# A change to a kernel

A Trainium2 kernel in raw Bass. Each change is traced through the code before it is run; then its result is given, and at the end why.

## The inputs

The reference program's inputs, by name, type and shape:

~~~text
L0_attn_x: float32 [2, 1024, 128]
L0_attn_Wq: float32 [128, 128]
L0_attn_bq: float32 [128]
L0_attn_Wk: float32 [128, 128]
L0_attn_bk: float32 [128]
L0_attn_Wv: float32 [128, 128]
L0_attn_bv: float32 [128]
L0_attn_Wo: float32 [128, 128]
L0_attn_bo: float32 [128]
L0_ffn_Wr: float32 [8, 128]
L0_ffn_br: float32 [8]
L0_ffn_W1: float32 [8, 512, 128]
L0_ffn_b1: float32 [8, 512]
L0_ffn_W2: float32 [8, 128, 512]
L0_ffn_b2: float32 [8, 128]
L1_attn_Wq: float32 [128, 128]
L1_attn_bq: float32 [128]
L1_attn_Wk: float32 [128, 128]
L1_attn_bk: float32 [128]
L1_attn_Wv: float32 [128, 128]
L1_attn_bv: float32 [128]
L1_attn_Wo: float32 [128, 128]
L1_attn_bo: float32 [128]
L1_ffn_Wg: float32 [128, 8]
L1_ffn_W1: float32 [8, 128, 512]
L1_ffn_b1: float32 [8, 512]
L1_ffn_W2: float32 [8, 512, 128]
L1_ffn_b2: float32 [8, 128]
L1_ffn_Ws1: float32 [128, 512]
L1_ffn_bs1: float32 [512]
L1_ffn_Ws2: float32 [512, 128]
L1_ffn_bs2: float32 [128]
~~~

## The kernel

This version passes the check below. Parts that the changes do not touch are left out, as marked.

~~~python
import numpy as np
import concourse.bass as bass
from concourse import mybir
FP32 = mybir.dt.float32
BF16 = mybir.dt.bfloat16
ALU = mybir.AluOpType
ACT = mybir.ActivationFunctionType
AX = mybir.AxisListType
ENG = mybir.EngineType
P = 128
B, S, D = 2, 1024, 128
T = B * S
NT = T // P
TPB = S // P
BANK = 512
NC = T // BANK
CPB = NC // B
F, E = 512, 8
FJ = F // P
H, HD = 16, 8
NEG = 10000.0
EPS = 1e-5
TOPK_EPS = 1e-9
SHARED = 0.1
UNDERFLOW = 105.0
MAX_BLOCKS = 48
GROUP = BANK // P
SLOT = 16
QUADS = 4
MAX_AT, BIAS_AT = HD, HD + 1
GROUPS = [(half, parity) for half in range(2) for parity in range(2)]
NEAR = [2, 2, 3, 3]
NEAR_KEYS = max(NEAR) * P
V_HEAD = 16
V_TILE = H * V_HEAD + V_HEAD
N_EXPS = 3
N_SQUARES = 4
ROUTED_AHEAD = 4
ROUNDING = 1.02
def slope(h):
    return 1.0 / 2.0 ** (h / H)
def head_at(half, quad, parity):
    return 8 * half + 4 * parity + quad
def blocks_of(L):
    return (L + 1) * NT + E - 1
def groups_of(L):
    n = blocks_of(L)
    return [range(g, min(g + GROUP, n)) for g in range(0, n, GROUP)]
class Signal:
    def __init__(self, nc, name, step=1):
        self.sem = nc.alloc_semaphore(name)
        self.n = 0
        self.base = 0
        self.step = step
    def by(self, instruction):
        self.n += self.step
        instruction.then_inc(self.sem, self.step)
        return self.n
    def at(self, k):
        return self.base + k * self.step
class Arm:
    def __init__(self, general):
        self.general = general
        self.near = [TPB] * 4 if general else NEAR
        self.keys = S if general else NEAR_KEYS
        self.searched = TPB if general else 1
    def key_tiles(self, i):
        return TPB
    def search_steps(self, b):
        steps = []
        for c in range(b * CPB, (b + 1) * CPB):
            for t in range(4 * c, 4 * c + 4):
                steps += [("tile", t, piece) for piece in range(self.searched)]
                if t == 4 * c + 1 and c > b * CPB:
                    steps.append(("place", c - 1, 0))
        return steps + [("place", (b + 1) * CPB - 1, 0)]
    def steps(self, b):
        return [(4 * c + g, c, g, j, self.near[g])
                for c in range(b * CPB, (b + 1) * CPB) for g in range(4) for j in range(self.near[g])]
def build(nc, a, out):
    tensor, scalar, vector, gpsimd, sync = nc.tensor, nc.scalar, nc.vector, nc.gpsimd, nc.sync
    def sb(name, shape, dt=FP32):
        return nc.alloc_sbuf_tensor(name, shape, dt)
# ... lines 84 to 128 left out
    before = sb("before", [P, P], BF16)
# ... lines 130 to 141 left out
    routed_x = [nc.dram_tensor(f"routed_x{L}", [blocks_of(L) * P, D], FP32).ap() for L in range(2)]
    routed_y = [nc.dram_tensor(f"routed_y{L}", [blocks_of(L) * P, D], FP32).ap() for L in range(2)]
# ... lines 144 to 161 left out
    SHARE = 10496
    share = sb("share", [P, SHARE])
    def view(at, shape):
        n = int(np.prod(shape))
        assert at + n <= SHARE
        names = "abc"[:len(shape)]
        return share[:, at:at + n].rearrange(f"p ({' '.join(names)}) -> p {' '.join(names)}", **dict(zip(names, shape)))
# ... lines 169 to 176 left out
    kp_general = w2_all[:, :, :, :].rearrange("p e j d -> p (e j d)").rearrange("p (h q k) -> p h q k", h=2, q=2)
    va_general = w1_all[:, :, :].rearrange("p e f -> p (e f)")[:, 0:TPB * V_TILE].rearrange("p (t c) -> p t c", c=V_TILE)
    picked1 = attn
    head_out = xnT[:, :].rearrange("p (t d) -> p t d", d=D)
    l0_cols = sb("l0_cols", [P, 3, NT])
    neg_max, row_sum, inv_sum = (l0_cols[:, n, :] for n in range(3))
    recips = sb("recips", [P, 2, NT])
    psum = nc.alloc_psum_tensor("psum", [P, 8 * BANK], FP32)
    banks = [psum[:, n * BANK:(n + 1) * BANK] for n in range(8)]
    pairs = [psum[:, n * BANK:(n + 2) * BANK] for n in (2, 4, 0)]
    turned = psum[:, 6 * BANK:8 * BANK]
    def sig(name):
        return Signal(nc, name)
    def dma(name):
        return Signal(nc, name, 16)
    eps_made, ident_made, const_made, mask_made, zeros_made, counting_made, ones_made, pads_made = map(sig, (
        "eps_made", "ident_made", "const_made", "mask_made", "zeros_made", "counting_made", "ones_made", "pads_made"))
    x_in = [dma(f"x_in{c}") for c in range(NC)]
    ids_in, biases_in, guard_in, shared_in, stored_out = map(dma, ("ids_in", "biases_in", "guard_in", "shared_in", "stored_out"))
    weights_in = [dma(f"weights_in{L}") for L in range(2)]
    experts_in = [dma(f"experts_in{L}") for L in range(2)]
    zeroed = [dma(f"zeroed{L}") for L in range(2)]
    scattered = [dma(f"scattered{L}") for L in range(2)]
    rows_in = [dma(f"rows_in{i}") for i in range(2)]
    y_stored = [dma(f"y_stored{i}") for i in range(2)]
    picked = [dma(f"picked{i}") for i in range(6)]
    dve_step, act_step, pool_step = sig("dve_step"), sig("act_step"), sig("pool_step")
    moments, std_made, normed, flipped, xnT_made = map(sig, ("moments", "std_made", "normed", "flipped", "xnT_made"))
    bq0_ready, bq1_ready = sig("bq0_ready"), sig("bq1_ready")
    qk_multiplied, qk_made, v_multiplied, v_made = map(sig, ("qk_multiplied", "qk_made", "v_multiplied", "v_made"))
    scored, max_made, exped, probs_flipped, probsT_made, valued, y_made, attn_multiplied, attn_read, attn_made = map(sig, (
        "scored", "max_made", "exped", "probs_flipped", "probsT_made", "valued", "y_made", "attn_multiplied",
        "attn_read", "attn_made"))
    routed, logits_made, centred, exped_logits, counted, counts_read, placed, named = map(sig, (
        "routed", "logits_made", "centred", "exped_logits", "counted", "counts_read", "placed", "named"))
    rows_flipped, rowsT_made, w1_made, up_done, hidden_made, down_done, y_read = map(sig, (
        "rows_flipped", "rowsT_made", "w1_made", "up_done", "hidden_made", "down_done", "y_read"))
    tanh_made, combined, gated, x_made = map(sig, ("tanh_made", "combined", "gated", "x_made"))
    proj_done, proj_read = sig("proj_done"), sig("proj_read")
    squared, summed, norms_read, norms_flipped, flag_made = map(sig, (
        "squared", "summed", "norms_read", "norms_flipped", "flag_made"))
    v1_multiplied, v1_made = sig("v1_multiplied"), sig("v1_made")
    searched, found_read, rows_placed = map(sig, ("searched", "found_read", "rows_placed"))
    shared_up, shared_hidden, shared_down, shared_read = map(sig, ("shared_up", "shared_hidden", "shared_down", "shared_read"))
    s_done, p_made, pv_done, heads_read, merged_made, projected = map(sig, (
        "s_done", "p_made", "pv_done", "heads_read", "merged_made", "projected"))
    every = [eps_made, ident_made, const_made, mask_made, zeros_made, counting_made, ones_made, pads_made, ids_in, biases_in,
             guard_in, shared_in, stored_out, dve_step, act_step, pool_step, moments, std_made, normed, flipped,
             xnT_made, bq0_ready, bq1_ready, qk_multiplied, qk_made, v_multiplied, v_made, scored, max_made, exped,
             probs_flipped, probsT_made, valued, y_made, attn_multiplied, attn_read, attn_made, routed, logits_made,
             centred, exped_logits, counted, counts_read, placed, named, rows_flipped, rowsT_made, w1_made, up_done,
             hidden_made, down_done, y_read, tanh_made, gated, x_made, proj_done, proj_read, squared, summed,
             norms_read, norms_flipped, flag_made, v1_multiplied, v1_made, searched, found_read, rows_placed, combined,
             shared_up, shared_hidden, shared_down, shared_read, s_done, p_made, pv_done, heads_read, merged_made,
             projected]
    every += x_in + weights_in + experts_in + zeroed + scattered + rows_in + y_stored + picked
    N_WEIGHTS = [10, 15]
    def part(c):
        return slice(4 * c, 4 * c + 4)
    def cols(c):
        return slice(c * BANK, (c + 1) * BANK)
    def over_experts(col):
        return col[:, :].unsqueeze(2).to_broadcast([P, NT, E])
    def bias_of(L, i):
        return bvo[:, L, i, :].unsqueeze(1).to_broadcast([P, 4, D])
    blocks_before = [0, blocks_of(0)]
    groups_before = [0, len(groups_of(0))]
    loads_before = [[0, 0], [len(groups_of(0)[i::2]) for i in range(2)]]
    def projections(b):
        c0, c1 = b * CPB, b * CPB + 1
        return [("q", c0, 0), ("q", c0, 1), ("q", c1, 0), ("q", c1, 1), ("near", b, 0), ("near", b, 1), ("all", c1, 0), ("all", c0, 0)]
    def projections_general():
        return [("q", c, half) for c in range(NC) for half in range(2)]
    def keys_of(A, b):
        if A.general:
            return kp_general, va_general
        return kp[:, b, :, :, :], va[:, b * max(NEAR):(b + 1) * max(NEAR), :]
    def ring_bank(n):
        return banks[2 + n % 3]
    def pool_scatter(L):
        gpsimd.wait_ge(placed.sem, placed.at(1 + 2 * L))
        for k in range(L + 1):
            for t in range(NT):
                scattered[L].by(gpsimd.indirect_dma_start(
                    out=routed_x[L][:, :], out_offset=bass.IndirectOffsetOnAxis(ap=slots_u[k][:, t:t + 1], axis=0),
                    in_=xn[:, t, :], in_offset=None))
    def pool_gather(L, k, b, target, signal):
        for t in range(b * TPB, (b + 1) * TPB):
            signal.by(gpsimd.indirect_dma_start(
                out=target[:, t, :], out_offset=None, in_=routed_y[L][:, :],
                in_offset=bass.IndirectOffsetOnAxis(ap=slots_u[k][:, t:t + 1], axis=0)))
    def pool(A):
        eps_made.by(gpsimd.memset(eps[:, :], EPS))
        t = pool_step.by(gpsimd.memset(ident[:, :], 0.0))
        gpsimd.wait_ge(pool_step.sem, t)
        ident_made.by(gpsimd.affine_select(
            out=ident[:, :], in_=ident[:, :], compare_op=ALU.not_equal, fill=1.0, base=0,
            pattern=[[-1, P]], channel_multiplier=1))
        zeros_made.by(gpsimd.memset(zeros[:, :], 0.0))
        t = pool_step.by(gpsimd.memset(mask[:, :], 0.0))
        gpsimd.wait_ge(pool_step.sem, t)
        mask_made.by(gpsimd.affine_select(
            out=mask[:, :], in_=mask[:, :], compare_op=ALU.is_ge, fill=-NEG, base=0,
            pattern=[[-1, P]], channel_multiplier=1))
        ones_made.by(gpsimd.memset(ones_f[:, :], 1.0))
        ones_made.by(gpsimd.memset(ones_b[:, :], 1.0))
        t = pool_step.by(gpsimd.memset(before[:, :], 1.0))
        gpsimd.wait_ge(pool_step.sem, t)
        t = pool_step.by(gpsimd.affine_select(
            out=before[:, :], in_=before[:, :], compare_op=ALU.is_gt, fill=0.0, base=0,
            pattern=[[1, P]], channel_multiplier=-1))
        gpsimd.wait_ge(pool_step.sem, t)
        counting_made.by(gpsimd.tensor_scalar(before[:, :], before[:, :], -1.0, None, ALU.add))
        for e in range(E):
            const_made.by(gpsimd.memset(first_rank[:, e:e + 1], float(E - e)))
        counting_made.by(gpsimd.memset(by_expert[:, :, :], 0.0))
        pads_made.by(gpsimd.memset(max_rows[:, :, :, :], 0.0))
        if not A.general:
            t = pool_step.by(gpsimd.memset(va[:, :, :], 0.0))
            gpsimd.wait_ge(pool_step.sem, t)
            pads_made.by(gpsimd.memset(
                va[:, :, 0:H * V_HEAD].rearrange("p t (h c) -> p t h c", c=V_HEAD)[:, :, :, HD:HD + 1], 1.0))
        gpsimd.wait_ge(normed.sem, normed.at(NC))
        gpsimd.wait_ge(zeroed[0].sem, zeroed[0].at(len(groups_of(0))))
        pool_scatter(0)
        gpsimd.wait_ge(xnT_made.sem, xnT_made.at(NC))
        gpsimd.wait_ge(scattered[0].sem, scattered[0].at(NT))
        for i in range(2):
            gpsimd.wait_ge(y_stored[i].sem, y_stored[i].at(loads_before[1][i]))
        for b in range(B):
            pool_gather(0, 0, b, xn, picked[b])
        gpsimd.wait_ge(normed.sem, normed.at(2 * NC))
        gpsimd.wait_ge(zeroed[1].sem, zeroed[1].at(len(groups_of(1))))
        pool_scatter(1)
        if not A.general:
            gpsimd.wait_ge(flag_made.sem, flag_made.at(1))
        yield
        if A.general:
            t = pool_step.by(gpsimd.memset(va_general[:, :, :], 0.0))
            gpsimd.wait_ge(pool_step.sem, t)
            t = pads_made.by(gpsimd.memset(
                va_general[:, :, 0:H * V_HEAD].rearrange("p t (h c) -> p t h c", c=V_HEAD)[:, :, :, HD:HD + 1], 1.0))
            gpsimd.wait_ge(pads_made.sem, t)
        gpsimd.wait_ge(scattered[1].sem, scattered[1].at(2 * NT))
        for i in range(2):
            gpsimd.wait_ge(y_stored[i].sem, y_stored[i].at(loads_before[1][i] + len(groups_of(1)[i::2])))
        for b in range(B):
            for k in range(2):
                pool_gather(1, k, b, (picked1, xn)[k], picked[2 + 2 * b + k])
        if A.general:
            yield
            for _ in range(2 * B - 1):
                yield
    def sp_weights0():
        ld = weights_in[0]
        for i, name in enumerate(("Wq", "Wk", "Wv", "Wo")):
            ld.by(sync.dma_start(wqkvo0[:, i, :], a[f"L0_attn_{name}"]))
        for i, name in enumerate(("bv", "bo")):
            ld.by(sync.dma_start(bvo[:, 0, i, :], a[f"L0_attn_{name}"].partition_broadcast(P)))
        ld.by(sync.dma_start(router_w[:, 0, :], a["L0_router"]))
        ld.by(sync.dma_start(router_b[:, :], a["L0_ffn_br"].partition_broadcast(P)))
        ld.by(sync.dma_start(b1[:, 0, 0:E, :], a["L0_b1"]))
        ld.by(sync.dma_start(b2_rows[0], a["L0_b2"].partition_broadcast(P).rearrange("p (e d) -> p e d", d=D)))
    def sp_weights1():
        ld = weights_in[1]
        ld.by(sync.dma_start(wq1[:, :, :], a["L1_Wq_slots"]))
        ld.by(sync.dma_start(wk1[:, :, :], a["L1_Wk_slots"]))
# ... lines 344 to 349 left out
        ld.by(sync.dma_start(key_rhs[:, :], a["key_rhs"]))
        for i, name in enumerate(("bv", "bo")):
            ld.by(sync.dma_start(bvo[:, 1, i, :], a[f"L1_attn_{name}"].partition_broadcast(P)))
        ld.by(sync.dma_start(router_w[:, 1, :], a["L1_router"]))
        ld.by(sync.dma_start(b1[:, 1, :, :], a["L1_b1"]))
        ld.by(sync.dma_start(shared_b2[:, :], a["L1_ffn_bs2"].partition_broadcast(P)))
        ld.by(sync.dma_start(limits[:, :], a["limits"]))
    def sp_experts(L):
        experts_in[L].by(sync.dma_start(w1_all[:, :, :], a[f"L{L}_W1"].rearrange("e d f -> d e f")))
        experts_in[L].by(sync.dma_start(w2_all[:, :, :, :].rearrange("p e j d -> p (e j) d"),
                                        a[f"L{L}_W2"].rearrange("e (j p) d -> p (e j) d", p=P)))
    def sp_zero(L):
        for group in groups_of(L):
            m = len(group)
            zeroed[L].by(sync.dma_start(
                routed_x[L][group[0] * P:(group[0] + m) * P, :].rearrange("(k p) d -> p k d", p=P),
                zeros[:, :].unsqueeze(1).to_broadcast([P, m, D])))
    def sp_routed(L):
        groups = groups_of(L)
        g0 = groups_before[L]
        def load_rows(g):
            if g0 + g >= 2:
                sync.wait_ge(rows_flipped.sem, rows_flipped.at(g0 + g - 1 if g >= 2 else g0))
            b0, m = groups[g][0], len(groups[g])
            rows_in[g % 2].by(sync.dma_start(
                rows[:, g % 2, 0:m, :], routed_x[L][b0 * P:(b0 + m) * P, :].rearrange("(k p) d -> p k d", p=P)))
        sync.wait_ge(scattered[L].sem, scattered[L].at(NT * (L + 1)))
        load_rows(0)
        load_rows(1)
        for g in range(len(groups)):
            if g + 2 < len(groups):
                load_rows(g + 2)
            b0, m = groups[g][0], len(groups[g])
            sync.wait_ge(y_read.sem, y_read.at(blocks_before[L] + groups[g][-1] + 1))
            y_stored[g % 2].by(sync.dma_start(
                routed_y[L][b0 * P:(b0 + m) * P, :].rearrange("(k p) d -> p k d", p=P), y_rows[:, g % 2, 0:m, :]))
    def sp(A):
        ids_in.by(sync.dma_start(ids[:, :, :], a["ids"]))
        x_dram = a["L0_attn_x"].rearrange("b (t p) d -> p (b t) d", p=P)
        for c in range(NC):
            x_in[c].by(sync.dma_start(x[:, part(c), :], x_dram[:, part(c), :]))
            if c == 0:
                for i, name in enumerate(("bq", "bk")):
                    biases_in.by(sync.dma_start(bqk0[:, i:i + 1], a[f"L0_attn_{name}"].rearrange("(p o) -> p o", o=1)))
        sp_weights0()
        sp_experts(0)
        sync.wait_ge(zeros_made.sem, zeros_made.at(1))
# ... lines 397 to 418 left out
    def pe_flip_xn(c, bank):
        for k in range(4):
            last = tensor.transpose(bank[:, k * P:(k + 1) * P], xn[:, 4 * c + k, :], ident[:, :])
        flipped.by(last)
    def pe_logits(L, c, bank):
        for t in range(4 * c, 4 * c + 4):
            last = tensor.matmul(bank[:, t * E:(t + 1) * E], xnT[:, t * P:(t + 1) * P], router_w[:, L, :],
                                 start=True, stop=True)
        routed.by(last)
    def pe_counts(L, bank):
        n = E * NT
        flat = chosen[:, :, :].rearrange("p e t -> p (e t)")
        tensor.wait_ge(counting_made.sem, counting_made.at(2))
        tensor.wait_ge(ones_made.sem, ones_made.at(2))
        tensor.wait_ge(centred.sem, centred.at(L + 1))
        tensor.matmul(bank[:, 0:n], before[:, :], flat, start=True, stop=True)
        counted.by(tensor.matmul(bank[:, n:2 * n], ones_b[:, :], flat, start=True, stop=True))
    def pe_routed(L):
# ... lines 437 to 439 left out
        def flip_rows(g):
            tensor.wait_ge(rows_in[g % 2].sem, rows_in[g % 2].at(loads_before[L][g % 2] + g // 2 + 1))
            if g >= 2:
                tensor.wait_ge(rowsT_made.sem, rowsT_made.at(g0 + g - 1))
            for k in range(len(groups[g])):
                last = tensor.transpose(banks[g % 2][:, k * P:(k + 1) * P], rows[:, g % 2, k, :], ident[:, :])
            rows_flipped.by(last)
        def up(b):
            g, k = divmod(b, GROUP)
            value[b] = nc.values_load(block_expert[L][0:1, b:b + 1], engines=[ENG.PE], min_val=0, max_val=E - 1)
            if k == 0:
                tensor.wait_ge(rowsT_made.sem, rowsT_made.at(g0 + g + 1))
            if b >= 2:
                tensor.wait_ge(hidden_made.sem, hidden_made.at(b0 + b - 1))
            tensor.wait_ge(w1_made.sem, w1_made.at(b0 + b + 1))
            for j in range(FJ):
                last = tensor.matmul(banks[2 + b % 2][:, j * P:(j + 1) * P], w1_block[:, b % 2, j * P:(j + 1) * P],
                                     rowsT[:, g % 2, k * P:(k + 1) * P], start=True, stop=True)
            up_done.by(last)
        def down(b):
            if b >= 4:
                tensor.wait_ge(y_read.sem, y_read.at(b0 + b - 3))
            tensor.wait_ge(hidden_made.sem, hidden_made.at(b0 + b + 1))
            for j in range(FJ):
                last = tensor.matmul(banks[4 + b % 4][:, 0:D], hidden[:, b % 3, j, :],
                                     w2_all[:, bass.ds(value[b], 1), j, :].rearrange("p o d -> p (o d)"),
                                     start=(j == 0), stop=(j == FJ - 1))
            down_done.by(last)
        tensor.wait_ge(named.sem, named.at(L + 1))
        tensor.wait_ge(experts_in[L].sem, experts_in[L].at(2))
        flip_rows(0)
        up(0)
# ... lines 472 to 478 left out
    def pe_l0_attention(A, b, beside):
        first = b * TPB
        def score(t):
            if t >= first + 2:
                tensor.wait_ge(exped.sem, exped.at(t - 1))
            w = A.key_tiles(t - first) * P
            for at in range(0, w, BANK):
                m = min(BANK, w - at)
                last = tensor.matmul(pairs[t % 2][:, at:at + m], qT[:, t * P:(t + 1) * P],
                                     kT[:, b * S + at:b * S + at + m], start=True, stop=True)
            scored.by(last)
        def flip_probs(t):
            if t > first:
                tensor.wait_ge(probsT_made.sem, probsT_made.at(t))
            tensor.wait_ge(exped.sem, exped.at(t + 1))
            for j in range(A.key_tiles(t - first)):
                last = tensor.transpose(turned[:, j * P:(j + 1) * P], probs[:, t % 2, j * P:(j + 1) * P], ident[:, :])
            probs_flipped.by(last)
        def value(t):
            n = A.key_tiles(t - first)
            if t > first:
                tensor.wait_ge(y_made.sem, y_made.at(t))
            tensor.wait_ge(probsT_made.sem, probsT_made.at(t + 1))
            for j in range(n):
                last = tensor.matmul(banks[0][:, 0:P], v[:, b * TPB + j, :], probsT[:, t % 2, j * P:(j + 1) * P],
                                     start=(j == 0), stop=(j == n - 1))
            valued.by(last)
        def project(t):
            if t > first:
                tensor.wait_ge(attn_read.sem, attn_read.at(t))
            tensor.wait_ge(y_made.sem, y_made.at(t + 1))
            attn_multiplied.by(tensor.matmul(banks[1][:, 0:D], yT[:, t % 2, :], wqkvo0[:, 3, :], start=True, stop=True))
        score(first)
        score(first + 1)
        for t in range(first, first + TPB):
            flip_probs(t)
            if t + 2 < first + TPB:
                score(t + 2)
            for step in beside.get(t - first, ()):
# ... lines 518 to 521 left out
    def pe_l0_last(b):
        t = (b + 1) * TPB - 1
        tensor.wait_ge(attn_read.sem, attn_read.at(t))
        tensor.wait_ge(y_made.sem, y_made.at(t + 1))
        attn_multiplied.by(tensor.matmul(banks[1][:, 0:D], yT[:, t % 2, :], wqkvo0[:, 3, :], start=True, stop=True))
    def pe_projections(A, jobs, n0, b):
# ... lines 528 to 543 left out
        def window(c):
            return slice(48 - 16 * c, 48 - 16 * c + 64)
        for k, (kind, c, half) in enumerate(jobs):
            n = n0 + k
            bank = ring_bank(n)
# ... lines 549 to 568 left out
    def sums_behind(b, k):
        return 6 * b + max(0, min(4, k - 1))
    def piece_of(A, b, piece):
        if A.general:
            return piece * BANK, BANK
        return S - NEAR_KEYS, NEAR_KEYS
    def pe_near(A, bank, b, half, k0, w):
        tensor.matmul(bank[:, 0:w], wk1[:, half, :], xnT[:, b * S + k0:b * S + k0 + w], start=True, stop=False)
        proj_done.by(tensor.matmul(bank[:, 0:w], key_lhs[:, half, :], key_rhs[:, k0:k0 + w], start=False, stop=True))
    def pe_values1(t0, n, bank):
        for k in range(n):
            last = tensor.matmul(bank[:, k * D:(k + 1) * D], xnT[:, (t0 + k) * P:(t0 + k + 1) * P], wv1[:, :],
                                 start=True, stop=True)
        v1_multiplied.by(last)
    def pe_search(A, b, step, taken):
        kind, at, piece = step
# ... lines 585 to 599 left out
        keys, _ = keys_of(A, b)
# ... lines 601 to 610 left out
    def pe_shared_up(n):
        c, j = divmod(n, FJ)
        if n > 0:
            tensor.wait_ge(shared_hidden.sem, shared_hidden.at(n))
        shared_up.by(tensor.matmul(banks[6], shared_w1[:, j * P:(j + 1) * P], xnT[:, cols(c)], start=True, stop=True))
    def pe_shared_down(n):
        c, k = divmod(n, 4)
        if k == 0:
            if c > 0:
                tensor.wait_ge(shared_read.sem, shared_read.at(c))
            tensor.wait_ge(shared_hidden.sem, shared_hidden.at(FJ * c + FJ))
        for j in range(FJ):
            last = tensor.matmul(banks[7][:, k * D:(k + 1) * D], hT[:, c % 2, j, k * P:(k + 1) * P], shared_w2[:, j, :],
                                 start=(j == 0), stop=(j == FJ - 1))
        if k == 3:
            shared_down.by(last)
# ... lines 627 to 647 left out
    def pe_heads(A, batches):
# ... lines 649 to 651 left out
        def take():
            n = ring[0]
            ring[0] += 1
            if n >= 2:
                tensor.wait_ge(heads_read.sem, heads_read.at(n - 1))
            return banks[6 + n % 2]
# ... lines 658 to 671 left out
        def project(c):
            bank = take()
            tensor.wait_ge(merged_made.sem, merged_made.at(c + 1))
            for k in range(4):
                last = tensor.matmul(bank[:, k * D:(k + 1) * D], mergedT[:, c % 2, k * P:(k + 1) * P], wo1[:, :],
                                     start=True, stop=True)
            projected.by(last)
# ... lines 679 to 696 left out
        scores(s0, steps[0])
        for s, step in enumerate(steps):
            if s + 1 < len(steps):
                scores(s0 + s + 1, steps[s + 1])
            multiply(s0 + s, step)
        project((batches[-1] + 1) * CPB - 1)
    def steps_before(A, b):
        return b * len(A.steps(0))
    def search_taken(A, b):
        return b * sum(2 if s[0] == "tile" else 1 for s in A.search_steps(0))
    def pe(A):
        tensor.wait_ge(ident_made.sem, ident_made.at(1))
# ... lines 709 to 721 left out
        for c in range(NC):
# ... lines 723 to 726 left out
            if c == 1:
                tensor.wait_ge(weights_in[0].sem, weights_in[0].at(N_WEIGHTS[0]))
            if c > 0:
                project0(c - 1)
# ... lines 731 to 738 left out
        def free_of_counts():
            tensor.wait_ge(logits_made.sem, logits_made.at(1))
            tensor.wait_ge(counts_read.sem, counts_read.at(1))
        pe_l0_attention(A, 0, {0: [free_of_counts]})
        pe_l0_last(0)
        tensor.wait_ge(attn_read.sem, attn_read.at(TPB))
        tensor.wait_ge(probsT_made.sem, probsT_made.at(TPB))
        pe_routed(0)
        tensor.wait_ge(hidden_made.sem, hidden_made.at(blocks_of(0)))
        tensor.wait_ge(y_read.sem, y_read.at(blocks_of(0)))
        def flips(*chunks):
            for c in chunks:
                tensor.wait_ge(normed.sem, normed.at(NC + c + 1))
                pe_flip_xn(c, banks[2 + c])
        pe_l0_attention(A, 1, {TPB - 1: [lambda: flips(0, 1)]})
        tensor.wait_ge(weights_in[1].sem, weights_in[1].at(N_WEIGHTS[1]))
        tensor.wait_ge(guard_in.sem, guard_in.at(1))
        tensor.wait_ge(probsT_made.sem, probsT_made.at(NT))
# ... lines 757 to 778 left out
        for _ in jobs:
# ... lines 780 to 782 left out
        else:
            pe_values1(TPB - max(NEAR), max(NEAR), banks[6])
            jobs = pe_projections(A, projections(1), 8, 1)
        for _ in range(4):
# ... lines 787 to 789 left out
        for _ in jobs:
            pass
        if not A.general:
            tensor.wait_ge(v1_made.sem, v1_made.at(1))
            pe_values1(2 * TPB - max(NEAR), max(NEAR), banks[6])
        tensor.wait_ge(logits_made.sem, logits_made.at(2))
        tensor.wait_ge(counts_read.sem, counts_read.at(2))
# ... lines 797 to 810 left out
        for b in range(B):
# ... lines 812 to 817 left out
            for piece in range(2):
                if piece == 1 or b > 0:
                    tensor.wait_ge(v1_made.sem, v1_made.at(2 * b + piece))
                pe_values1(b * TPB + 4 * piece, 4, banks[6])
            tensor.wait_ge(proj_read.sem, proj_read.at(2 * NC + 4 * (b + 1)))
            tensor.wait_ge(v1_made.sem, v1_made.at(2 * b + 2))
# ... lines 824 to 831 left out
    def act_root(i, c):
        scalar.wait_ge(moments.sem, moments.at(i + 1))
        std_made.by(scalar.activation(std[:, part(c)], mv[:, part(c), 1], ACT.Sqrt, bias=eps[:, 0:1]))
    def act_copy_xnT(i, c, bank):
        scalar.wait_ge(flipped.sem, flipped.at(i + 1))
        xnT_made.by(scalar.activation(xnT[:, cols(c)], bank, ACT.Copy))
    def act_routed(L, func):
        b0 = blocks_before[L]
        scalar.wait_ge(weights_in[L].sem, weights_in[L].at(N_WEIGHTS[L]))
        scalar.wait_ge(named.sem, named.at(L + 1))
        for b in range(blocks_of(L)):
# ... lines 843 to 850 left out
    def act_l0_attention(A, b, beside):
        first = b * TPB
        def exp(t):
            w = A.key_tiles(t - first) * P
            if t >= 2:
                scalar.wait_ge(probs_flipped.sem, probs_flipped.at(t - 1))
            scalar.wait_ge(max_made.sem, max_made.at(t + 1))
            exped.by(scalar.activation(probs[:, t % 2, 0:w], pairs[t % 2][:, 0:w], ACT.Exp,
                                       bias=neg_max[:, t:t + 1], accum_out=row_sum[:, t:t + 1]))
        exp(first)
        for t in range(first, first + TPB):
            w = A.key_tiles(t - first) * P
            if t >= 2:
                scalar.wait_ge(valued.sem, valued.at(t - 1))
            scalar.wait_ge(probs_flipped.sem, probs_flipped.at(t + 1))
            probsT_made.by(scalar.activation(probsT[:, t % 2, 0:w], turned[:, 0:w], ACT.Copy))
            if t + 1 < first + TPB:
                exp(t + 1)
            for step in beside.get(t - first, ()):
                step()
            if t >= 2:
                scalar.wait_ge(attn_multiplied.sem, attn_multiplied.at(t - 1))
            scalar.wait_ge(valued.sem, valued.at(t + 1))
            y_made.by(scalar.activation(yT[:, t % 2, :], banks[0][:, 0:P], ACT.Copy))
    def act_tanh0(c):
        scalar.wait_ge(picked[c // 2].sem, picked[c // 2].at(TPB))
        tanh_made.by(scalar.activation(ffn[:, part(c), :], xn[:, part(c), :], ACT.Tanh, scale=0.5))
    def act_projections(A, jobs, n0, i0):
        i = i0
        for k, (kind, c, half) in enumerate(jobs):
            n = n0 + k
            bank = ring_bank(n)
            scalar.wait_ge(proj_done.sem, proj_done.at(n + 1))
            if kind == "near":
                act_near(A, c, half, 0, bank)
            elif kind == "q":
                t = proj_read.by(scalar.activation(qp[:, half, cols(c)], bank, ACT.Identity, bias=bq1_made[:, half:half + 1],
                                                   scale=HD ** -0.5))
                if A.general:
                    yield
                    continue
                if i >= N_SQUARES:
                    scalar.wait_ge(summed.sem, summed.at(i - N_SQUARES + 1))
                scalar.wait_ge(proj_read.sem, t)
                squared.by(scalar.activation(squares[:, i % N_SQUARES, :], qp[:, half, cols(c)], ACT.Square))
                i += 1
            else:
                b = c // CPB
                if c % CPB == CPB - 1:
                    t = act_step.by(scalar.mul(last_key[:, b:b + 1], bank[:, BANK - 1:BANK], -1.0))
                    scalar.wait_ge(act_step.sem, t)
                if i >= N_SQUARES:
                    scalar.wait_ge(summed.sem, summed.at(i - N_SQUARES + 1))
                proj_read.by(scalar.activation(squares[:, i % N_SQUARES, :], bank, ACT.Square, bias=last_key[:, b:b + 1]))
                i += 1
            yield
    def act_near(A, b, half, piece, bank):
        keys, _ = keys_of(A, b)
        k0, w = piece_of(A, b, piece)
        at = k0 - (S - A.keys)
        scalar.activation(keys[:, half, 0, at:at + w], bank[:, 0:w], ACT.Copy, scale=slot_cols[:, 0:1])
        proj_read.by(scalar.activation(keys[:, half, 1, at:at + w], bank[:, 0:w], ACT.Copy, scale=slot_cols[:, 1:2]))
    def act_shared_up(n):
        c, j = divmod(n, FJ)
        if j == 0 and c >= 2:
            scalar.wait_ge(shared_down.sem, shared_down.at(c - 1))
        scalar.wait_ge(shared_up.sem, shared_up.at(n + 1))
        shared_hidden.by(scalar.activation(hT[:, c % 2, j, :], banks[6], ACT.Silu, bias=b1[:, 1, E, j:j + 1]))
    def act_heads(A, batches, beside):
        s0 = steps_before(A, batches[0])
        for s in range(sum(len(A.steps(b)) for b in batches)):
            n = s0 + s
            for half in range(2):
# ... lines 924 to 932 left out
    def act(A):
# ... lines 934 to 936 left out
        def project0(c):
            for i in range(2):
                scalar.wait_ge(qk_multiplied.sem, qk_multiplied.at(2 * c + i + 1))
                bank = banks[2 + 2 * (c % 2) + i]
                if i == 0:
                    qk_made.by(scalar.activation(qT[:, cols(c)], bank, ACT.Relu, bias=bq0_scaled[:, 0:1], scale=float(D) ** -0.5))
                else:
                    qk_made.by(scalar.activation(kT[:, cols(c)], bank, ACT.Relu, bias=bqk0[:, 1:2]))
# ... lines 945 to 957 left out
        def copies(*chunks):
            for c in chunks:
                act_copy_xnT(NC + c, c, banks[2 + c])
        act_l0_attention(A, 1, {
            3: [lambda: act_tanh0(0), lambda: act_tanh0(1)],
            5: [lambda: act_root(NC, 0), lambda: act_root(NC + 1, 1), lambda: act_tanh0(2), lambda: act_tanh0(3)],
            7: [lambda: scalar.wait_ge(weights_in[1].sem, weights_in[1].at(N_WEIGHTS[1])), lambda: copies(0, 1)],
        })
        act_root(NC + 2, 2)
# ... lines 967 to 981 left out
        for _ in jobs:
# ... lines 983 to 987 left out
        for _ in jobs:
# ... lines 989 to 1000 left out
        def gate(c):
            scalar.wait_ge(combined.sem, combined.at(c + 1))
            tanh_made.by(scalar.activation(picked1[:, part(c), :], ffn[:, part(c), :], ACT.Tanh, scale=0.5))
# ... lines 1004 to 1021 left out
    def dve_moments(c):
        for t in range(4 * c, 4 * c + 4):
            last = dve_step.by(vector.bn_stats(stats[:, t, :], x[:, t, :]))
        vector.wait_ge(dve_step.sem, last)
        for t in range(4 * c, 4 * c + 4):
            last = vector.bn_aggr(mv[:, t, :], stats[:, t, :])
        moments.by(last)
    def dve_normalise(i, c):
        vector.wait_ge(std_made.sem, std_made.at(i + 1))
        last = dve_step.by(vector.reciprocal(rstd[:, part(c)], std[:, part(c)]))
        vector.wait_ge(dve_step.sem, last)
        for t in range(4 * c, 4 * c + 4):
            last = vector.tensor_scalar(xn[:, t, :], x[:, t, :], mv[:, t, 0:1], rstd[:, t:t + 1], ALU.subtract, ALU.mult)
        normed.by(last)
# ... lines 1036 to 1049 left out
    def dve_dispatch(L, bank):
# ... lines 1051 to 1085 left out
        last = dve_step.by(vector.tensor_tensor(
            place[:, :, :], place[:, :, :], base[:, 0:E].unsqueeze(2).to_broadcast([P, E, NT]), ALU.add))
        for k, o in enumerate(as_et):
            yield
            vector.wait_ge(dve_step.sem, last)
# ... lines 1091 to 1104 left out
    def dve_route_top_one():
        vector.wait_ge(const_made.sem, const_made.at(E))
        vector.wait_ge(ones_made.sem, ones_made.at(2))
        vector.wait_ge(counting_made.sem, counting_made.at(2))
        vector.wait_ge(routed.sem, routed.at(NC))
        flat = banks[0][:, 0:NT * E].rearrange("p (t e) -> p t e", e=E)
        t = logits_made.by(vector.tensor_tensor(
            logits[:, :, :], flat, router_b[:, :].unsqueeze(1).to_broadcast([P, NT, E]), ALU.add))
        yield
        vector.wait_ge(logits_made.sem, t)
        yield from dve_one_hot(logits, hot[0], top1)
        yield from dve_dispatch(0, banks[1])
# ... lines 1117 to 1143 left out
    def dve_routed(L):
# ... lines 1145 to 1147 left out
        def copy_rowsT(g):
            m = len(groups[g]) * P
            if g >= 2:
                vector.wait_ge(up_done.sem, up_done.at(b0 + groups[g - 2][-1] + 1))
            vector.wait_ge(rows_flipped.sem, rows_flipped.at(g0 + g + 1))
            rowsT_made.by(vector.tensor_copy(rowsT[:, g % 2, 0:m], banks[g % 2][:, 0:m]))
        def fetch_w1(b):
            value[b] = nc.values_load(block_expert[L][0:1, b:b + 1], engines=[ENG.DVE], min_val=0, max_val=E - 1)
            if b >= 2:
                vector.wait_ge(up_done.sem, up_done.at(b0 + b - 1))
            w1_made.by(vector.tensor_copy(
                w1_block[:, b % 2, :], w1_all[:, bass.ds(value[b], 1), :].rearrange("p o f -> p (o f)")))
        vector.wait_ge(experts_in[L].sem, experts_in[L].at(2))
        if L == 1:
            vector.wait_ge(shared_in.sem, shared_in.at(3))
# ... lines 1163 to 1166 left out
        for b in range(n_blocks):
# ... lines 1168 to 1172 left out
            if k == 0 and g >= 2:
                vector.wait_ge(y_stored[g % 2].sem, y_stored[g % 2].at(loads_before[L][g % 2] + g // 2))
            vector.wait_ge(down_done.sem, down_done.at(b0 + b + 1))
            y_read.by(vector.tensor_tensor(
                y_rows[:, g % 2, k, :], banks[4 + b % 4][:, 0:D],
                b2_rows[L][:, bass.ds(value[b], 1), :].rearrange("p o d -> p (o d)"), ALU.add))
    def dve_gate0(c):
        vector.wait_ge(attn_made.sem, attn_made.at(4 * c + 4))
        vector.wait_ge(tanh_made.sem, tanh_made.at(c + 1))
        last = dve_step.by(vector.scalar_tensor_tensor(
            out=ffn[:, part(c), :], in0=ffn[:, part(c), :], scalar=1.0, in1=xn[:, part(c), :], op0=ALU.add, op1=ALU.mult))
        vector.wait_ge(dve_step.sem, last)
        last = dve_step.by(vector.scalar_tensor_tensor(
            out=ffn[:, part(c), :], in0=ffn[:, part(c), :], scalar=0.5, in1=attn[:, part(c), :], op0=ALU.mult, op1=ALU.mult))
        vector.wait_ge(dve_step.sem, last)
        t = x_made.by(vector.tensor_tensor(x[:, part(c), :], x[:, part(c), :], ffn[:, part(c), :], ALU.add))
        vector.wait_ge(x_made.sem, t)
    def dve_gate1(c):
        vector.wait_ge(tanh_made.sem, tanh_made.at(NC + c + 1))
        last = dve_step.by(vector.tensor_scalar(picked1[:, part(c), :], picked1[:, part(c), :], 0.5, 0.5, ALU.mult, ALU.add))
        vector.wait_ge(dve_step.sem, last)
        last = dve_step.by(vector.tensor_tensor(picked1[:, part(c), :], picked1[:, part(c), :], ffn[:, part(c), :], ALU.mult))
        vector.wait_ge(dve_step.sem, last)
        last = dve_step.by(vector.tensor_tensor(ffn[:, part(c), :], picked1[:, part(c), :], bias_of(1, 1), ALU.mult))
        vector.wait_ge(dve_step.sem, last)
        last = gated.by(vector.tensor_tensor(x[:, part(c), :], x[:, part(c), :], ffn[:, part(c), :], ALU.add))
        vector.wait_ge(gated.sem, last)
    def dve_l0_attention(A, b, beside):
        first = b * TPB
        def scale(t):
            i = t - first
            w = A.key_tiles(i) * P
            pair = pairs[t % 2]
            vector.wait_ge(scored.sem, scored.at(t + 1))
            if (i + 1) * P < w:
                vector.tensor_scalar(pair[:, (i + 1) * P:w], pair[:, (i + 1) * P:w], -NEG, None, ALU.add)
            last = dve_step.by(vector.tensor_tensor(pair[:, i * P:(i + 1) * P], pair[:, i * P:(i + 1) * P], mask[:, :], ALU.add))
            vector.wait_ge(dve_step.sem, last)
            max_made.by(vector.tensor_reduce(neg_max[:, t:t + 1], pair[:, 0:w], AX.X, ALU.max, negate=True))
        def output(t):
            vector.wait_ge(exped.sem, exped.at(t + 1))
            last = dve_step.by(vector.reciprocal(inv_sum[:, t:t + 1], row_sum[:, t:t + 1]))
            vector.wait_ge(attn_multiplied.sem, attn_multiplied.at(t + 1))
            vector.wait_ge(dve_step.sem, last)
            last = attn_read.by(vector.scalar_tensor_tensor(
                out=attn[:, t, :], in0=banks[1][:, 0:D], scalar=inv_sum[:, t:t + 1], in1=bvo[:, 0, 1, :],
                op0=ALU.mult, op1=ALU.add))
            vector.wait_ge(attn_read.sem, last)
            attn_made.by(vector.tensor_relu(attn[:, t, :], attn[:, t, :]))
        scale(first)
        scale(first + 1)
        for t in range(first, first + TPB):
            if t + 2 < first + TPB:
                scale(t + 2)
            for step in beside.get(t - first, ()):
                step()
            if t > first:
                output(t - 1)
        output(first + TPB - 1)
    def dve_values1(A, b, piece, n, at, tiles):
        _, values = keys_of(A, b)
        vector.wait_ge(v1_multiplied.sem, v1_multiplied.at(n + 1))
        for k in range(tiles):
            last = vector.tensor_tensor(
                values[:, at + k, 0:H * V_HEAD].rearrange("p (h c) -> p h c", c=V_HEAD)[:, :, 0:HD],
                banks[6][:, k * D:(k + 1) * D].rearrange("p (h d) -> p h d", d=HD),
                bvo[:, 1, 0, :].rearrange("p (h d) -> p h d", d=HD), ALU.add)
        v1_made.by(last)
    def dve_search(A, b, step, taken):
        kind, at, piece = step
# ... lines 1243 to 1270 left out
    def search_count(A, k):
        n = 0
        for b in range(B):
            for i, (kind, _, _) in enumerate(A.search_steps(b)):
                n += 2 if kind == "tile" else 1
                if k < n:
                    return b * len(A.search_steps(0)) + i + 1
    def dve_shared(c):
        vector.wait_ge(shared_down.sem, shared_down.at(c + 1))
        shared_read.by(vector.scalar_tensor_tensor(
            out=ffn[:, part(c), :], in0=banks[7].rearrange("p (k d) -> p k d", d=D), scalar=SHARED,
            in1=shared_b2[:, :].unsqueeze(1).to_broadcast([P, 4, D]), op0=ALU.mult, op1=ALU.add))
    def dve_guard():
        vector.wait_ge(norms_flipped.sem, norms_flipped.at(1))
        last = dve_step.by(vector.tensor_reduce(
            norm_row[:, :, :, :], banks[7][0:1, 0:P].rearrange("o (w b c h) -> o w b h c", w=2, b=B, c=CPB), AX.X, ALU.max))
        vector.wait_ge(dve_step.sem, last)
        last = dve_step.by(vector.tensor_tensor(norm_row[:, 0, :, :], norm_row[:, 0, :, :], norm_row[:, 1, :, :], ALU.mult))
        vector.wait_ge(dve_step.sem, last)
        last = dve_step.by(vector.tensor_tensor(
            norm_row[:, 0, :, :], norm_row[:, 0, :, :], limits[:, :].unsqueeze(1).to_broadcast([1, B, H]), ALU.subtract))
        vector.wait_ge(dve_step.sem, last)
        last = dve_step.by(vector.tensor_reduce(
            worst[:, :], norm_row[:, 0, :, :].rearrange("o b h -> o (b h)"), AX.X, ALU.max))
        vector.wait_ge(dve_step.sem, last)
        flag_made.by(vector.tensor_scalar(flag[:, :], worst[:, :], 0.0, None, ALU.is_lt))
    def dve_combine(c):
        last = None
        for k, (source, weight) in enumerate(((picked1, weight1), (xn, weight2))):
            vector.wait_ge(picked[2 + 2 * (c // 2) + k].sem, picked[2 + 2 * (c // 2) + k].at(TPB))
            if last is not None:
                vector.wait_ge(dve_step.sem, dve_step.by(last))
            for t in range(4 * c, 4 * c + 4):
                last = vector.scalar_tensor_tensor(
                    out=ffn[:, t, :], in0=source[:, t, :], scalar=weight[:, t:t + 1], in1=ffn[:, t, :],
                    op0=ALU.mult, op1=ALU.add)
        combined.by(last)
    def dve_heads(A, batches, beside):
        ring = [batches[0] * CPB * 5]
        u_first = 4 * batches[0] * CPB
        done = steps_before(A, batches[0])
        def take():
            n = ring[0]
            ring[0] += 1
            return banks[6 + n % 2]
        def project(c):
            bank = take()
            vector.wait_ge(projected.sem, projected.at(c + 1))
            dve_output(A, c, bank)
        for u in range(u_first, u_first + 4 * CPB * len(batches)):
# ... lines 1321 to 1343 left out
    def dve_output(A, c, bank):
        rows_ = bank.rearrange("p (k d) -> p k d", d=D)
        if A.general or c == 0:
            heads_read.by(vector.tensor_copy(head_out[:, part(c), :], rows_))
            return
        dve_finish(c, rows_, heads_read)
    def dve_finish(c, heads, signal):
        last = signal.by(vector.tensor_tensor(picked1[:, part(c), :], heads, picked1[:, part(c), :], ALU.mult))
        vector.wait_ge(signal.sem, last)
        x_made.by(vector.tensor_tensor(x[:, part(c), :], x[:, part(c), :], picked1[:, part(c), :], ALU.add))
    def dve_finish_copied(A, c):
        vector.wait_ge(heads_read.sem, heads_read.at(5 * NC if A.general else 6))
        dve_finish(c, head_out[:, part(c), :], dve_step)
    def dve(A):
        def values0(c):
            vector.wait_ge(v_multiplied.sem, v_multiplied.at(c + 1))
            t = v_made.by(vector.tensor_tensor(v[:, part(c), :], banks[6 + c % 2].rearrange("p (k d) -> p k d", d=D),
                                               bias_of(0, 0), ALU.add))
            vector.wait_ge(v_made.sem, t)
            v_made.by(vector.tensor_relu(v[:, part(c), :], v[:, part(c), :]))
        for c in range(NC):
            vector.wait_ge(x_in[c].sem, x_in[c].at(1))
            dve_moments(c)
            if c > 0:
# ... lines 1368 to 1371 left out
        dve_normalise(NC - 1, NC - 1)
        vector.wait_ge(weights_in[0].sem, weights_in[0].at(N_WEIGHTS[0]))
        values0(0)
        values0(1)
        routing = dve_route_top_one()
        for _ in range(ROUTED_AHEAD):
# ... lines 1378 to 1380 left out
        vector.wait_ge(mask_made.sem, mask_made.at(1))
        dve_l0_attention(A, 0, {i: [lambda: next(routing, None)] * 2 for i in range(TPB)})
        for _ in routing:
            pass
        dve_routed(0)
        vector.wait_ge(weights_in[1].sem, weights_in[1].at(N_WEIGHTS[1]))
        bq1_ready.by(vector.scalar_tensor_tensor(out=bq1_made[:, :], in0=bq1[:, :], scalar=HD ** -0.5,
                                                 in1=slot_cols[:, 2:4], op0=ALU.mult, op1=ALU.add))
# ... lines 1389 to 1401 left out
        for _ in range(ROUTED_AHEAD + 1):
# ... lines 1403 to 1405 left out
        for _ in routing:
# ... lines 1407 to 1453 left out
    for program in quick:
        for _ in program:
            pass
    for s in every:
        s.base = s.n
    with nc.If(held < 1):
# ... lines 1460 to 1466 left out
def bf16_bits(values):
    return (np.ascontiguousarray(values, np.float32).view(np.uint32) >> 16).astype(np.uint16)
def in_slots(columns):
    out = np.zeros(columns.shape[:-1] + (2, P), np.float32)
    for half in range(2):
        for quad in range(QUADS):
            for parity in range(2):
                at, h = 32 * quad + SLOT * parity, head_at(half, quad, parity)
                out[..., half, at:at + HD] = columns[..., h * HD:(h + 1) * HD]
    return out
def kernel(**inputs):
# ... lines 1478 to 1489 left out
    for L in range(2):
# ... lines 1491 to 1495 left out
    wo = np.zeros((P, D), np.float32)
    for at, (half, parity) in enumerate(GROUPS):
        for quad in range(QUADS):
            h = head_at(half, quad, parity)
# ... lines 1500 to 1528 left out
    aps = {k: nc.dram_tensor(k, v.shape, mybir.dt.from_np(v.dtype), kind="ExternalInput").ap() for k, v in arrays.items()}
    out = nc.dram_tensor("y", (B, S, D), FP32, kind="ExternalOutput").ap()
# ... lines 1531 to 1534 left out
~~~

## The check

Each version is built for the chip and then run in the instruction-level simulator with its race detector on. The run must end, and the outputs must be finite and agree with the reference within bounds. A version can fail by a data race, a semaphore race, a deadlock, NaN or inf, wrong values, a read of memory that it has not written, or a refusal by the build. The simulator fills memory that was never written with NaN and refuses most reads of bytes that still belong to an earlier tile.

## Change 1, to the kernel above

~~~diff
--- before.py
+++ after.py
@@ -196,10 +196,10 @@
     weights_in = [dma(f"weights_in{L}") for L in range(2)]
     experts_in = [dma(f"experts_in{L}") for L in range(2)]
     zeroed = [dma(f"zeroed{L}") for L in range(2)]
-    scattered = [dma(f"scattered{L}") for L in range(2)]
+    scattered = [[dma(f"scattered{L}_{i}") for i in range(2)] for L in range(2)]
     rows_in = [dma(f"rows_in{i}") for i in range(2)]
     y_stored = [dma(f"y_stored{i}") for i in range(2)]
-    picked = [dma(f"picked{i}") for i in range(6)]
+    picked = [[dma(f"picked{i}_{n}") for n in range(2)] for i in range(6)]
     dve_step, act_step, pool_step = sig("dve_step"), sig("act_step"), sig("pool_step")
     moments, std_made, normed, flipped, xnT_made = map(sig, ("moments", "std_made", "normed", "flipped", "xnT_made"))
     bq0_ready, bq1_ready = sig("bq0_ready"), sig("bq1_ready")
@@ -229,7 +229,7 @@
              norms_read, norms_flipped, flag_made, v1_multiplied, v1_made, searched, found_read, rows_placed, combined,
              shared_up, shared_hidden, shared_down, shared_read, s_done, p_made, pv_done, heads_read, merged_made,
              projected]
-    every += x_in + weights_in + experts_in + zeroed + scattered + rows_in + y_stored + picked
+    every += x_in + weights_in + experts_in + zeroed + rows_in + y_stored + sum(scattered + picked, [])
     N_WEIGHTS = [10, 15]
     def part(c):
         return slice(4 * c, 4 * c + 4)
@@ -257,11 +257,17 @@
         gpsimd.wait_ge(placed.sem, placed.at(1 + 2 * L))
         for k in range(L + 1):
             for t in range(NT):
-                scattered[L].by(gpsimd.indirect_dma_start(
+                n, signal = (k * NT + t) // 2, scattered[L][t % 2]
+                if n > 0:
+                    gpsimd.wait_ge(signal.sem, signal.at(n))
+                signal.by(gpsimd.indirect_dma_start(
                     out=routed_x[L][:, :], out_offset=bass.IndirectOffsetOnAxis(ap=slots_u[k][:, t:t + 1], axis=0),
                     in_=xn[:, t, :], in_offset=None))
-    def pool_gather(L, k, b, target, signal):
+    def pool_gather(L, k, b, target, signals):
         for t in range(b * TPB, (b + 1) * TPB):
+            n, signal = (t - b * TPB) // 2, signals[t % 2]
+            if n > 0:
+                gpsimd.wait_ge(signal.sem, signal.at(n))
             signal.by(gpsimd.indirect_dma_start(
                 out=target[:, t, :], out_offset=None, in_=routed_y[L][:, :],
                 in_offset=bass.IndirectOffsetOnAxis(ap=slots_u[k][:, t:t + 1], axis=0)))
@@ -300,7 +306,8 @@
         gpsimd.wait_ge(zeroed[0].sem, zeroed[0].at(len(groups_of(0))))
         pool_scatter(0)
         gpsimd.wait_ge(xnT_made.sem, xnT_made.at(NC))
-        gpsimd.wait_ge(scattered[0].sem, scattered[0].at(NT))
+        for signal in scattered[0]:
+            gpsimd.wait_ge(signal.sem, signal.at(NT // 2))
         for i in range(2):
             gpsimd.wait_ge(y_stored[i].sem, y_stored[i].at(loads_before[1][i]))
         for b in range(B):
@@ -317,7 +324,8 @@
             t = pads_made.by(gpsimd.memset(
                 va_general[:, :, 0:H * V_HEAD].rearrange("p t (h c) -> p t h c", c=V_HEAD)[:, :, :, HD:HD + 1], 1.0))
             gpsimd.wait_ge(pads_made.sem, t)
-        gpsimd.wait_ge(scattered[1].sem, scattered[1].at(2 * NT))
+        for signal in scattered[1]:
+            gpsimd.wait_ge(signal.sem, signal.at(NT))
         for i in range(2):
             gpsimd.wait_ge(y_stored[i].sem, y_stored[i].at(loads_before[1][i] + len(groups_of(1)[i::2])))
         for b in range(B):
@@ -373,7 +381,8 @@
             b0, m = groups[g][0], len(groups[g])
             rows_in[g % 2].by(sync.dma_start(
                 rows[:, g % 2, 0:m, :], routed_x[L][b0 * P:(b0 + m) * P, :].rearrange("(k p) d -> p k d", p=P)))
-        sync.wait_ge(scattered[L].sem, scattered[L].at(NT * (L + 1)))
+        for signal in scattered[L]:
+            sync.wait_ge(signal.sem, signal.at(NT * (L + 1) // 2))
         load_rows(0)
         load_rows(1)
         for g in range(len(groups)):
@@ -873,7 +882,8 @@
             scalar.wait_ge(valued.sem, valued.at(t + 1))
             y_made.by(scalar.activation(yT[:, t % 2, :], banks[0][:, 0:P], ACT.Copy))
     def act_tanh0(c):
-        scalar.wait_ge(picked[c // 2].sem, picked[c // 2].at(TPB))
+        for signal in picked[c // 2]:
+            scalar.wait_ge(signal.sem, signal.at(TPB // 2))
         tanh_made.by(scalar.activation(ffn[:, part(c), :], xn[:, part(c), :], ACT.Tanh, scale=0.5))
     def act_projections(A, jobs, n0, i0):
         i = i0
@@ -1297,7 +1307,8 @@
     def dve_combine(c):
         last = None
         for k, (source, weight) in enumerate(((picked1, weight1), (xn, weight2))):
-            vector.wait_ge(picked[2 + 2 * (c // 2) + k].sem, picked[2 + 2 * (c // 2) + k].at(TPB))
+            for signal in picked[2 + 2 * (c // 2) + k]:
+                vector.wait_ge(signal.sem, signal.at(TPB // 2))
             if last is not None:
                 vector.wait_ge(dve_step.sem, dve_step.by(last))
             for t in range(4 * c, 4 * c + 4):
~~~

### Trace

1. Hunks in order.
 - Declarations: `scattered` becomes 2 layers × 2 signals, `picked` becomes 6 × 2 signals, all with step 16.
 - `every`: the nested lists are flattened with `sum(scattered + picked, [])`.
 - `pool_scatter`: selects `scattered[L][t % 2]` and adds a Pool wait at `n = (k * NT + t) // 2`.
 - `pool_gather`: takes a pair `signals`, selects by `t % 2`, and waits at `n = (t - b * TPB) // 2`.
 - `pool`, layer 0: waits for both scatter signals at `NT // 2`.
 - `pool`, layer 1: waits for both at `NT`.
 - `sp_routed`: waits for both at `NT * (L + 1) // 2`.
 - `act_tanh0`: waits for both of `picked[c // 2]` at `TPB // 2`.
 - `dve_combine`: waits for both of its picked pair at `TPB // 2`.
 No buffer, shape, bank or DMA operand changes.

2. Constants: T = 2048, NT = 16, TPB = 8, NC = 4, CPB = 2. `Signal.at(k)` gives `base + 16 * k`, and `by` adds 16 per DMA.

3. Does the scatter's wait name a count that earlier DMAs can supply? For L = 0, k = 0:
 - t = 0: n = 0, signal 0, no wait, total issued 16.
 - t = 1: n = 0, signal 1, no wait, 16.
 - t = 2: n = 1, signal 0, waits 16, then issues to 32.
 - t = 7: n = 3, signal 1, which has carried t = 1, 3, 5, so waits 48, then 64.
 - t = 15: n = 7, signal 1, waits 112, then 128.
 Every wait equals exactly what was issued earlier on that signal, so Pool never waits for its own unissued DMA.

4. Does the count survive the turn from k = 0 to k = 1 in layer 1? At k = 1, t = 0, n = 16 // 2 = 8, and signal 0 carried eight DMAs (t = 0, 2, ..., 14), value 128. At k = 1, t = 1, n = 17 // 2 = 8 and signal 1 also has eight. At k = 1, t = 15, n = 31 // 2 = 15, signal 1, wait 240, final 256. Parity continues because NT is even.

5. Final scatter waits. Layer 0: 8 per signal, and `NT // 2` = 8 in Pool and `NT * 1 // 2` = 8 in SP. Layer 1: 16 per signal, and Pool's `NT` = 16 and SP's `16 * 2 // 2` = 16. Precedence of `*` and `//` is left to right, so 32 // 2 = 16. Both signals are awaited on each side, so no scatter escapes before `load_rows(0)` reads `routed_x`.

6. Gather counts. For b = 0, t = 0..7: n = 0, 0, 1, 1, 2, 2, 3, 3 with signals 0, 1, 0, 1 and so on. At t = 6 signal 0 has carried t = 0, 2, 4, three DMAs, and the wait is `at(3)`. For b = 1, t = 8..15: `t % 2` begins at 0 because 8 is even, and t - 8 gives the same n. Each signal ends at 4, and `TPB // 2` = 4.

7. Could one gather pair serve two calls and break n, which restarts at 0? Layer 0 passes `picked[b]`, indices 0 and 1. Layer 1 passes `picked[2 + 2 * b + k]`: (0,0)→2, (0,1)→3, (1,0)→4, (1,1)→5. Each call has its own pair within an arm. Both call sites now pass a pair without being edited, since `picked[b]` is itself a list of two. Six pairs match indices 0 to 5.

8. Consumers of the gathers. `act_tanh0(c)` for c = 0..3 takes pairs 0, 0, 1, 1, and reads `xn[:, part(c), :]`, whose four tiles alternate signals. Waiting for both at 4 covers all eight tiles of the batch. `dve_combine(c)` with c = 3, k = 1 takes pair 2 + 2 + 1 = 5, the gather of b = 1, k = 1 into `xn`. Pair 4 goes with `picked1`. This matches `(picked1, xn)[k]` in Pool.

9. Can a wait be met by different increments? The Trainium skill's DMA page warns that two DMAs in flight on one semaphore let a later one's early engine completions fill the count. Here the second DMA on a signal is issued only after the value reaches 16·n, so at most one is in flight per signal. At t = 2 the value 16 can come only from the full t = 0 DMA. The consumers wait for the final total, which needs every increment. The value is fully determined at each wait.

10. Two scatters remain in flight together, one per signal. Do they touch the same rows? They write `routed_x[L]` rows named by `slots_u`, the same concurrency as a strict subset of what was open earlier, when all 16 or 32 could fly. The placement arithmetic is partly left out (dve_dispatch), but these indices are unaltered. Before them stand `zeroed[L].at(len(groups_of(L)))` and `placed.at(1 + 2 * L)`, both kept. Two gathers write different `target[:, t, :]` tiles, so those are disjoint by t.

11. Was any protection removed with the old waits? The old Pool wait before layer 0's gather into `xn` ordered it behind scatter reads of `xn`; the two-signal loop keeps that. `xnT_made.at(NC)`, `y_stored` and `normed.at(2 * NC)` remain. In layer 1 the gather into `xn` again follows both `scattered[1]` at 16. The `y_stored` waits still precede reads of `routed_y`.

12. Do the new Pool waits create a cycle? The Pool queue blocks only on its own earlier DMAs. The page on DMA says the engines do not wait on semaphores; waits sit on the issuing sequencer. These DMAs had all their inputs ready when issued, so they complete without any other engine. Other engines only see Pool reaching later waits somewhat later; nothing they hold is needed by these completions. No circle forms.

13. The bases for the second arm. `for s in every: s.base = s.n` needs Signal objects. `scattered + picked` is a list of 8 lists, and summing from `[]` gives 16 signals. The prefix lists are flat signals, so the concatenation is flat. In the next arm `at(n)` adds the base, while n counts from the arm's start, as it must: after base B, first DMA takes the issued total to B + 16 and the next wait is B + 16. Even if a previous DMA of the first arm were still open, B + 16 is the complete issued total, so it cannot be met early. The body of the If is left out; `every` still includes each altered signal.

14. Names and legality. `n` and `signal` are locals in both helpers; `signal` in `pool` and `sp_routed` overwrites nothing printed. `dve_combine` uses `k` in the outer loop and `signal` in the inner one, with `last` untouched. Waits on gpsimd, scalar, sync and vector are the forms already used. Semaphores grow by 2 + 6 = 8; the printed signals come to about a hundred before that, below the 256 of a NeuronCore. Whether unseen code holds some is not printed.

15. Would a left-out line still say `scattered[L].sem` or `picked[i].sem`? Those would fail on a list. All printed uses are converted: Pool twice, SP once, ACT once, DVE once. sp, act and dve bodies are partly left out, and no such use can be inferred from the printed lines.

16. Weighing: no printed line yields a fault. The riskiest new access is the mid-sequence wait in `pool_scatter` across k = 1 and across the arm's base; it is closed by `n = (k * NT + t) // 2` with even NT, and by the flattened `every`. The forecast is a pass, with leftover doubt only in unseen lines.

Verdict before the run: it passes the check (chance of passing: 95 in 100).

### Result

The version passed the check. It also gave the right result on a Trainium2 chip.

## Why change 1 passed

A near version failed with a semaphore race:

~~~text
SemaphoreRace: Pool (I-92) waits for semaphore $123 scattered0 >= 16, which can be met by Pool (I-86) (incremented it to 16) and also by Pool (I-89) (incremented it to 32): on hardware the wait may pass after either.
~~~

From that version to this one (the hunks that bear on the fault; 6 others are left out):

~~~diff
--- before.py
+++ after.py
@@ -35,5 +35,4 @@
 V_TILE = H * V_HEAD + V_HEAD
 N_EXPS = 3
-IN_FLIGHT = 2
 N_SQUARES = 4
 ROUTED_AHEAD = 4
@@ -198,8 +197,8 @@
     experts_in = [dma(f"experts_in{L}") for L in range(2)]
     zeroed = [dma(f"zeroed{L}") for L in range(2)]
-    scattered = [dma(f"scattered{L}") for L in range(2)]
+    scattered = [[dma(f"scattered{L}_{i}") for i in range(2)] for L in range(2)]
     rows_in = [dma(f"rows_in{i}") for i in range(2)]
     y_stored = [dma(f"y_stored{i}") for i in range(2)]
-    picked = [dma(f"picked{i}") for i in range(6)]
+    picked = [[dma(f"picked{i}_{n}") for n in range(2)] for i in range(6)]
     dve_step, act_step, pool_step = sig("dve_step"), sig("act_step"), sig("pool_step")
     moments, std_made, normed, flipped, xnT_made = map(sig, ("moments", "std_made", "normed", "flipped", "xnT_made"))
@@ -259,13 +258,15 @@
         for k in range(L + 1):
             for t in range(NT):
-                if k * NT + t >= IN_FLIGHT:
-                    gpsimd.wait_ge(scattered[L].sem, scattered[L].at(k * NT + t - IN_FLIGHT + 1))
-                scattered[L].by(gpsimd.indirect_dma_start(
+                n, signal = (k * NT + t) // 2, scattered[L][t % 2]
+                if n > 0:
+                    gpsimd.wait_ge(signal.sem, signal.at(n))
+                signal.by(gpsimd.indirect_dma_start(
                     out=routed_x[L][:, :], out_offset=bass.IndirectOffsetOnAxis(ap=slots_u[k][:, t:t + 1], axis=0),
                     in_=xn[:, t, :], in_offset=None))
-    def pool_gather(L, k, b, target, signal):
-        for n, t in enumerate(range(b * TPB, (b + 1) * TPB)):
-            if n >= IN_FLIGHT:
-                gpsimd.wait_ge(signal.sem, signal.at(n - IN_FLIGHT + 1))
+    def pool_gather(L, k, b, target, signals):
+        for t in range(b * TPB, (b + 1) * TPB):
+            n, signal = (t - b * TPB) // 2, signals[t % 2]
+            if n > 0:
+                gpsimd.wait_ge(signal.sem, signal.at(n))
             signal.by(gpsimd.indirect_dma_start(
                 out=target[:, t, :], out_offset=None, in_=routed_y[L][:, :],
~~~

The easiest place to break is the new throttle in `pool_scatter`, a wait in the middle of a run of DMAs. The near version kept two DMAs open on one semaphore and waited for `k * NT + t - IN_FLIGHT + 1`. At layer 0, t = 2, that is `scattered0 >= 16`, with the DMAs of t = 0 and t = 1 both issued. The message says that Pool (I-86) and Pool (I-89) can each meet the wait; they are likely those two scatters.

The rule comes from the Trainium skill's page on DMA: each transfer raises its semaphore in parts from up to 16 engines, so a later transfer's early parts can fill an earlier one's count.

This version picks `scattered[L][t % 2]` and waits for `signal.at(n)` before each further DMA on it. At t = 2 only the scatter of t = 0 has ever incremented signal 0, so 16 means that it has landed. At k = 1, t = 0, n is 8, exactly the eight earlier DMAs on signal 0. `pool_gather` does the same with `signals[t % 2]`; its t = 6 waits for 3, after t = 0, 2 and 4. Two DMAs can still be open, one per semaphore.

The original kernel also shared one semaphore, but waited only for the total of all its DMAs, such as `scattered[0].at(NT)`, which needs every increment.

The trace in hindsight. The forecast was right. Step 9 decided it: at most one DMA is in flight per signal, so "At t = 2 the value 16 can come only from the full t = 0 DMA". Steps 3, 4 and 6 supply the counts, and these recount correctly: waits of 16, 48 and 112 in layer 0, 128 and 240 at k = 1, and 3 at the gather's t = 6. Steps 10, 13, 14 and 15 left doubts over `dve_dispatch`, the body of the `If`, hidden semaphores and unseen uses. The result shows that the build accepts the unseen uses and the semaphore count. Whether the body of the `If` was executed is not shown.

To carry over. When a wait is added between DMAs that share a semaphore, check whether a later DMA is already in flight on it at that wait. A wait for the full issued total is determined; a wait for an earlier partial total needs a semaphore per in-flight slot, unless each increment it does not count is ordered after the wait or after the increments it counts.
